# A change to a kernel

A Trainium2 kernel in raw Bass. Each change is traced through the code before it is run; then its result is given, and at the end why.

## The inputs

From the reference program:

~~~python
kernel_name = 'mk_adaln_ffn_d1_seqx_r4_cf9f3c'
_drawn_inputs = setup_inputs
def setup_inputs(seed: int=0):
    np.random.seed(seed)
    _w = jnp.asarray
    def _rec_inputs():
        import jax
        import jax.numpy as jnp
        _rk = jax.random.key(seed)
        x = -0.000125 + 0.9999 * jax.random.normal(jax.random.fold_in(_rk, 1), (128, 64, 256), jnp.float32)
        _lenS = 64 - jax.random.randint(jax.random.fold_in(_rk, 7), (128,), 0, max(1, 64 // 4) + 1, jnp.int32)
        _lenS2 = 64 - jax.random.randint(jax.random.fold_in(_rk, 8), (128,), 0, max(1, 64 // 4) + 1, jnp.int32)
        cond_1024 = 0.00513981 + 1.0024 * jax.random.normal(jax.random.fold_in(_rk, 11), (128, 256), jnp.float32)
        return (x, cond_1024)
    x, cond_1024 = _rec_inputs()
    def _L0_cond_setup():
        import jax, jax.numpy as jnp
        import numpy as np
        IN_FEATURES = 256
        OUT_FEATURES = 256
        BATCH = 32
        SEQ = 256
        EPS = 1e-08
        key = jax.random.key(seed)
        k1, k2, k3 = jax.random.split(key, 3)
        Efou = jax.random.normal(k1, (BATCH, SEQ, IN_FEATURES), dtype=jnp.float32)
        y = jax.random.normal(k2, (BATCH, IN_FEATURES), dtype=jnp.float32)
        weight = jax.random.normal(k3, (IN_FEATURES, OUT_FEATURES), dtype=jnp.float32)
        return {'Efou': Efou, 'y': y, 'weight': weight}
    _L0_cond_all = _L0_cond_setup()
    _L0_cond_in = {k: v for k, v in _L0_cond_all.items() if k in ('weight',)}
    del _L0_cond_all
    def _L0_ffn_setup():
        import jax, jax.numpy as jnp
        import numpy as np
        TOP_K = 2
        CAP_FACTOR = 1.25
        def _gelu(x):
            return 0.5 * x * (1.0 + jnp.tanh(jnp.sqrt(2.0 / jnp.pi) * (x + 0.044715 * x ** 3)))
        key = jax.random.key(seed)
        ks = jax.random.split(key, 6)
        B, S, D, F, E = (4, 512, 256, 1024, 8)
        return {'hidden_states': jax.random.normal(ks[0], (B, S, D), dtype=jnp.float32), 'wr': jax.random.normal(ks[1], (E, D), dtype=jnp.float32) * 0.02, 'w1': jax.random.normal(ks[2], (E, D, F), dtype=jnp.float32) * 0.02, 'b1': jnp.zeros((E, F), dtype=jnp.float32), 'w2': jax.random.normal(ks[3], (E, F, D), dtype=jnp.float32) * 0.02, 'b2': jnp.zeros((E, D), dtype=jnp.float32)}
    _L0_ffn_all = _L0_ffn_setup()
    _L0_ffn_in = {k: v for k, v in _L0_ffn_all.items() if k in ('wr', 'w1', 'b1', 'w2', 'b2')}
    del _L0_ffn_all
    return {'x': x, 'cond_1024': cond_1024, 'L0_cond_weight': _L0_cond_in['weight'], 'L0_ffn_wr': _L0_ffn_in['wr'], 'L0_ffn_w1': _L0_ffn_in['w1'], 'L0_ffn_b1': _L0_ffn_in['b1'], 'L0_ffn_w2': _L0_ffn_in['w2'], 'L0_ffn_b2': _L0_ffn_in['b2']}
def setup_inputs(seed=0):
    import zlib
    import numpy as np
    out = dict(_drawn_inputs(seed))
    spreads = {'L0_ffn_b1': (0.0, 0.305), 'L0_ffn_b2': (0.0, 0.1)}
    factors = {}
    for name, (base, spread) in spreads.items():
        noise = np.random.default_rng([zlib.crc32(name.encode()), seed]).standard_normal(out[name].shape)
        drawn = base * np.exp(spread * noise) if base else spread * noise
        out[name] = jnp.asarray(drawn.astype(out[name].dtype))
    for name, factor in factors.items():
        out[name] = (out[name] * factor).astype(out[name].dtype)
    return out
~~~

## The kernel

This version passes the check below. Parts that the changes do not touch are left out, as marked.

~~~python
from contextlib import ExitStack
import numpy as np
import concourse.bass as bass
from concourse import mybir
F32 = mybir.dt.float32
F32R = mybir.dt.float32r
BF16 = mybir.dt.bfloat16
I32 = mybir.dt.int32
ALU = mybir.AluOpType
ACT = mybir.ActivationFunctionType
AX_X = mybir.AxisListType.X
P = 128
B, S, D = 128, 64, 256
E, F, TOP_K = 8, 1024, 2
T = B * S
CAP = max(8, int(max(1, T * TOP_K // E) * 1.25))
KC = D // P
FC = F // P
EPS = 1e-8
TILES = 4
ROWS = TILES * P
GROUPS = T // ROWS
GB = ROWS // S
SUBS = 2
SLOTS = SUBS * P
BLOCKS = CAP // SLOTS
LEAST = 4
LAG = 3
TILES_E = CAP // P
COLS = E * TILES_E + SUBS
TABLE = P * COLS
RING = 4
OPEN = 2
assert CAP % SLOTS == 0 and ROWS == 512 and T % (4 * ROWS) == 0
WCOLS = KC * F
PIECE = 512
PIECES = 2 * WCOLS // PIECE
PAD = SUBS * P
NO_SLOT = float(1 << 22)
BIG = 3.0e38
def build(nc, x, cond, w, wr_t, w1, b1_t, w2, b2, ident, tri, expert_low, slot_base, token_ids,
          plan_consts, empty_table, out):
    hidden = nc.dram_tensor("hidden", [T + PAD, D], F32, kind="Internal").ap()
    table = nc.dram_tensor("table", [TABLE, 2], I32, kind="Internal").ap()
    x_rows = x.rearrange("b s d -> (b s) d").rearrange("(g j p) d -> g p j d", j=TILES, p=P)
    out_rows = out[0:T, :].rearrange("(g j p) d -> g p j d", j=TILES, p=P)
    hidden_rows = hidden[0:T, :].rearrange("(g j p) d -> g p j d", j=TILES, p=P)
    table_rows = table.rearrange("(p c) v -> p c v", p=P)
    w1_rows = w1.rearrange("e (k p) f -> e p k f", p=P)
    w2_rows = w2.rearrange("e (c p) d -> e p c d", p=P)
    with ExitStack() as ctx:
        def sb(name, shape, dt=F32):
            return ctx.enter_context(nc.sbuf_tensor("sb_" + name, shape, dt))
        def sem(name):
            return ctx.enter_context(nc.semaphore(name))
        bank = [ctx.enter_context(nc.psum_tensor(f"bank{i}", [P, 512], F32)) for i in range(8)]
# ... lines 57 to 60 left out
        low_sb = sb("expert_low", [P, E])
        base_sb = sb("slot_base", [P, E])
        ids_sb = sb("ids", [P, T // P], I32)
        cond_sb = sb("cond", [P, D])
        w_sb = sb("w", [P, KC, D])
        wsq_sb = sb("wsq", [P, KC, D])
        wr_sb = sb("wr", [P, KC, E])
        b1_sb = sb("b1", [P, E * FC])
        b2_sb = sb("b2", [P, E * D])
        warm_sb = sb("warm", [P, 1])
        b1_now = [sb(f"b1_now{u}", [P, FC]) for u in range(2)]
        zero_sb = sb("zero", [P, D])
        plan_sb = sb("plan_consts", [P, BLOCKS + (E + 1) * E])
        steps_e = sb("steps_e", [P, E, BLOCKS])
        count_e = sb("count_e", [P, E + 1])
        sums_e = sb("sums_e", [P, E + 1, E])
# ... lines 77 to 89 left out
        RE = [P, TILES, E]
# ... lines 91 to 97 left out
        before = sb("before", [P, E], BF16)
# ... lines 99 to 123 left out
        XT = KC * SLOTS
        xt_hi = sb("xt_hi", [P, XT], F32R)
        xt_lo = sb("xt_lo", [P, XT], F32R)
        h_raw = [sb(f"h_raw{i}", [P, SLOTS]) for i in range(RING)]
        h_hi = [sb(f"h_hi{i}", [P, SLOTS], F32R) for i in range(RING)]
        h_lo = [sb(f"h_lo{i}", [P, SLOTS], F32R) for i in range(RING)]
        y_sb = [sb(f"y{s}", [P, D]) for s in range(SUBS)]
        first_in = sem("first_in")
# ... lines 132 to 158 left out
        pay_ready = sem("pay_ready")
        pool_paced = sem("pool_paced")
        sp_paced = sem("sp_paced")
        bias_now = sem("bias_now")
        totals_done = sem("totals_done")
        plan_step = sem("plan_step")
        plan_ready = sem("plan_ready")
        first_loaded = sem("first_loaded")
        filled_ready = sem("filled_ready")
        table_loaded = sem("table_loaded")
        gather_listed = sem("gather_listed")
        add_listed = sem("add_listed")
        gathered_first = sem("gathered_first")
        gathered_third = sem("gathered_third")
        gathered = sem("gathered")
        w_hi_done = sem("w_hi_done")
        w_lo_done = sem("w_lo_done")
        xt_hi_done = sem("xt_hi_done")
        xt_ready = sem("xt_ready")
        xt_used = sem("xt_used")
        h_open = sem("h_open")
        gelu_done = sem("gelu_done")
        h_ready = sem("h_ready")
        y_done = sem("y_done")
        y_biased = sem("y_biased")
        y_ready = sem("y_ready")
        CONSTS = 5
        SPLIT_AT = (2, 3, 4, 5)
        assert PIECES == 2 * len(SPLIT_AT) and LEAST > LAG == 3 and BLOCKS < 16
        y_bank = [bank[2], bank[3]]
        h_bank = bank[4:8]
        out_filled = 16 * (SUBS + GROUPS)
        PEEL = 4
        FILLING = GROUPS - 3
        def plan_of(eng, e):
            both = eng.value_load(plan[0:1, bass.ds(e, 1)], min_val=0)
            before = both // 16
            return before, before + both % 16 + LEAST
        def all_blocks(eng, less=0):
            at = less * (E + 1) + E
            return eng.value_load(plan[0:1, at:at + 1], min_val=16 * (E * LEAST - less * LAG)) // 16
        block = ctx.enter_context(nc.Block())
        @block.sync
        def _(sp):
            sp.dma_start(cond_sb[:, :], cond).then_inc(first_in, 16)
            sp.dma_start(ident_sb[:, :], ident).then_inc(first_in, 16)
# ... lines 205 to 208 left out
            for s in range(SUBS):
                rows = slice(T + s * P, T + (s + 1) * P)
                sp.dma_start(hidden[rows, :], zero_sb[:, :]).then_inc(pad_zero, 16)
                sp.dma_start(out[rows, :], zero_sb[:, :]).then_inc(out_written, 16)
            def load_weights(e):
                sp.dma_start(w_raw[:, 0:WCOLS].rearrange("p (k f) -> p k f", k=KC),
                             w1_rows[e, :, :, :]).then_inc(w_loaded, 16)
                sp.dma_start(w_raw[:, WCOLS:2 * WCOLS].rearrange("p (c d) -> p c d", c=FC),
                             w2_rows[e, :, :, :]).then_inc(w_loaded, 16)
            load_weights(0)
            for tile, src in ((plan_sb, plan_consts), (b1_sb, b1_t),
                              (b2_sb, b2.rearrange("e d -> (e d)").partition_broadcast(P))):
                sp.dma_start(tile[:, :], src).then_inc(late_in, 16)
            def stage1(g, u, t, refill=True):
                sp.wait_ge(x_loaded[u], 16 * (t + 1))
                sp.dma_start(out_rows[g, :, :, :], x_sb[u][:, :, :]).then_inc(out_written, 16)
                if refill:
                    sp.wait_ge(out_written, 16 * (g + 1 + SUBS))
                    sp.sem_inc(sp_paced)
                    sp.wait_ge(t_done, g + 1)
                    sp.dma_start(x_sb[u][:, :, :], x_rows[g + 2, :, :, :]).then_inc(x_loaded[u], 16)
# ... lines 230 to 256 left out
        def _(pool):
            pool.wait_ge(table_empty, 16)
            def scatter(g, u, t):
                pool.wait_ge(pay_ready, g + 1)
                pool.sem_inc(pool_paced)
                for j in range(TILES):
                    for c in range(TOP_K):
                        pool.indirect_dma_start(
                            table, bass.IndirectOffsetOnAxis(slots[u][:, c, j:j + 1], axis=0),
                            pay[u][:, c, j, :], None, bounds_check=TABLE - 1, oob_is_err=False,
                        ).then_inc(scattered[u], 16)
            def gather(into=xg, block_ids=gather_ids, landed=gathered):
                for s in range(SUBS):
                    pool.indirect_dma_start(
                        into[:, s, :], None, hidden,
                        bass.IndirectOffsetOnAxis(block_ids[:, s:s + 1], axis=0),
                    ).then_inc(landed, 16)
            def list_block(k, tile):
                ids = table_sb[:, bass.ds(tile, SUBS), 0]
                pool.tensor_copy(gather_ids[:, :], ids)
                pool.tensor_copy(ids_ring[:, bass.ds((k % 4) * SUBS, SUBS)], ids).then_inc(gather_listed, 1)
            def first_blocks(source):
                pool.tensor_copy(ids_ring[:, 0:LAG * SUBS], source[:, 0:LAG * SUBS, 0]).then_inc(gather_listed, LAG)
                pool.wait_ge(gather_listed, LAG)
                gather(xg_first, ids_ring, gathered_first)
                gather(xg, ids_ring[:, SUBS:2 * SUBS])
                gather(xg_third, ids_ring[:, 2 * SUBS:], gathered_third)
# ... lines 284 to 293 left out
            for g in range(GROUPS - 2, GROUPS):
                scatter(g, g % 2, g // 2)
            def add_tile(b, s):
                pool.indirect_dma_start(
                    out, bass.IndirectOffsetOnAxis(add_ids[:, s:s + 1], axis=0),
                    y_sb[s][:, :], None, compute_op=ALU.add,
                ).then_inc(added, 16)
            def adds_landed(b):
                pool.wait_ge(added, b * (16 * SUBS) + 16 * SUBS)
                pool.sem_inc(y_free, SUBS)
            def begin_adds(b):
                pool.wait_ge(y_ready, b * SUBS + 1)
                pool.sem_inc(pool_paced)
                pool.tensor_copy(add_ids[:, :], ids_ring[:, bass.ds((b % 4) * SUBS, SUBS)]).then_inc(add_listed, 1)
                pool.wait_ge(add_listed, b + 1)
                pool.sem_inc(pool_paced)
                add_tile(b, 0)
            def end_adds(b):
                pool.wait_ge(y_ready, b * SUBS + 2)
                pool.sem_inc(pool_paced)
                add_tile(b, 1)
                adds_landed(b)
            def one_block(b, tile):
                k = b + LAG
                begin_adds(b)
                pool.wait_ge(t_done, GROUPS + k)
                pool.sem_inc(pool_paced)
                list_block(k, tile)
                pool.wait_ge(gather_listed, k + 1)
                pool.sem_inc(pool_paced)
                gather()
                end_adds(b)
            with pool.If(is_filled == 0):
                pool.wait_ge(pad_zero, 16 * SUBS)
                for u in range(2):
                    pool.wait_ge(hid_stored[u], 16 * (GROUPS // 2))
# ... lines 330 to 338 left out
            pool.wait_ge(table_loaded, 16)
            pool.sem_inc(y_free, SUBS)
            pool.wait_ge(out_written, out_filled)
            pool.wait_ge(plan_ready, 1)
# ... lines 343 to 345 left out
            with pool.Fori(1, E) as e:
                both = pool.value_load(plan[0:1, bass.ds(e + (E + 1), 1)], min_val=0)
                start = both // 16
                with pool.Fori(start, start + both % 16 + LEAST) as b:
                    one_block(b, e * TILES_E + (b - start) * SUBS)
            rest = all_blocks(pool, less=1)
            one_block(rest, E * TILES_E)
            for i in (1, 2):
                begin_adds(rest + i)
                end_adds(rest + i)
        @block.tensor
        def _(pe):
            def transpose_x(u, count):
                pe.wait_ge(x_loaded[u], count)
                for k in range(KC):
                    for j in range(TILES):
                        mm = pe.transpose(bank[k][:, j * P:(j + 1) * P], x_sb[u][:, j, k * P:(k + 1) * P],
                                          ident_sb[:, :])
                mm.then_inc(t_done, 1)
            pe.wait_ge(first_in, 16 * 3)
            for k in range(KC):
# ... lines 367 to 375 left out
            def positions(g):
                pe.wait_ge(mask_ready, g + 1)
                if isinstance(g, int) and g == FILLING:
                    pe.matmul(bank[7][:, TILES * E:TILES * E + 1], ones_sb[:, :], before[:, 0:1],
                              start=True, stop=True)
                pe.matmul(bank[7][:, 0:TILES * E], tri_sb[:, :], mask[:, :, :].rearrange("p j e -> p (j e)"),
                          start=True, stop=False)
                for j in range(1, TILES):
                    pe.matmul(bank[7][:, j * E:TILES * E], ones_sb[:, :],
                              mask[:, 0:TILES - j, :].rearrange("p j e -> p (j e)"), start=False, stop=False)
                pe.matmul(bank[7][:, 0:TILES * E].rearrange("p (j e) -> p j e", e=E), ones_sb[:, :],
                          before[:, :].unsqueeze(1).to_broadcast(RE), start=False, stop=True).then_inc(pos_done, 1)
            def stage1(g, u, t, more=True):
                pe.wait_ge(xs_ready, KC * (g + 1))
                for o in range(KC):
                    for k in range(KC):
                        mm = pe.matmul(bank[2 + o][:, :], w_sb[:, k, o * P:(o + 1) * P], xs_t[:, k, :],
                                       start=(k == 0), stop=(k == KC - 1))
                    mm.then_inc(m_done, 1)
                if not (isinstance(g, int) and g == 0):
                    positions(g - 1)
                if more:
                    transpose_x(1 - u, 16 * (t + u + 1))
                pe.wait_ge(hid_ready, KC * (g + 1))
                for j in range(TILES):
                    for k in range(KC):
                        mm = pe.matmul(bank[6][:, j * E:(j + 1) * E], hid_t[:, k, j * P:(j + 1) * P],
                                       wr_sb[:, k, :], start=(k == 0), stop=(k == KC - 1))
                mm.then_inc(l_done, 1)
                if not (isinstance(g, int) and g == 0):
                    pe.wait_ge(hid_copied, 2 * g)
                for j in range(TILES):
                    for k in range(KC):
                        mm = pe.transpose(bank[4 + j // 2][:, (j % 2) * D + k * P:(j % 2) * D + (k + 1) * P],
                                          hid_t[:, k, j * P:(j + 1) * P], ident_sb[:, :])
                mm.then_inc(back_done, 1)
            for g in range(2):
                stage1(g, g, 0)
            with pe.Fori(1, GROUPS // 2 - 1) as t:
                for u in range(2):
                    stage1(t * 2 + u, u, t)
            for g in range(GROUPS - 2, GROUPS):
                stage1(g, g % 2, g // 2, more=(g < GROUPS - 1))
            positions(GROUPS - 1)
            for j in range(TILES):
                pe.matmul(bank[6][:, 0:E], ones_sb[:, :], mask[:, j, :], start=(j == 0), stop=False)
            pe.matmul(bank[6][:, 0:E], ones_sb[:, :], before[:, :], start=False, stop=True)\
                .then_inc(totals_done, 1)
            def transpose_block(rows=xg):
                for k in range(KC):
                    for s in range(SUBS):
                        mm = pe.transpose(bank[0][:, k * SLOTS + s * P:k * SLOTS + (s + 1) * P],
                                          rows[:, s, k * P:(k + 1) * P], ident_sb[:, :])
                mm.then_inc(t_done, 1)
            def first_product(u, f):
                h = h_bank[f % RING][:, 0:SLOTS]
                for k in range(KC):
                    cols = slice(k * F + f * P, k * F + (f + 1) * P)
                    rows = slice(k * SLOTS, (k + 1) * SLOTS)
                    pe.matmul(h, w_hi[u][:, cols], xt_hi[:, rows], start=(k == 0), stop=False)
                    pe.matmul(h, w_hi[u][:, cols], xt_lo[:, rows], start=False, stop=False)
                    mm = pe.matmul(h, w_lo[u][:, cols], xt_hi[:, rows], start=False, stop=(k == KC - 1))
                if f == FC - 1:
                    mm.then_inc(xt_used, 1)
                if f < RING:
                    mm.then_inc(h_open, 1)
            def second_product(u, f):
                cols = slice(WCOLS + f * D, WCOLS + (f + 1) * D)
                for s in range(SUBS):
                    hi = h_hi[f % RING][:, s * P:(s + 1) * P]
                    lo = h_lo[f % RING][:, s * P:(s + 1) * P]
                    y = y_bank[s][:, 0:D]
                    pe.matmul(y, hi, w_hi[u][:, cols], start=(f == 0), stop=False)
                    pe.matmul(y, hi, w_lo[u][:, cols], start=False, stop=False)
                    mm = pe.matmul(y, lo, w_hi[u][:, cols], start=False, stop=(f == FC - 1))
                    if f == FC - 1:
                        mm.then_inc(y_done, 1)
                if f < FC - RING:
                    mm.then_inc(h_open, 1)
            def one_block(u, u_next, b, weights=None):
                first_product(u, 2)
                first_product(u, 3)
                pe.wait_ge(gathered, b * (16 * SUBS) + 16 * SUBS)
                transpose_block()
                pe.wait_ge(h_ready, b * FC + 1)
                first_product(u, 4)
                pe.wait_ge(h_ready, b * FC + 2)
                second_product(u, 0)
                first_product(u, 5)
                second_product(u, 1)
                pe.wait_ge(h_ready, b * FC + 4)
                first_product(u, 6)
                second_product(u, 2)
                first_product(u, 7)
                second_product(u, 3)
                pe.wait_ge(h_ready, b * FC + 6)
                second_product(u, 4)
                second_product(u, 5)
                if weights is not None:
                    pe.wait_ge(w_lo_done, weights)
                pe.wait_ge(xt_ready, b + 2)
                first_product(u_next, 0)
                pe.wait_ge(h_ready, b * FC + 8)
                second_product(u, 6)
                first_product(u_next, 1)
                second_product(u, 7)
            pe.wait_ge(gathered_first, 16 * SUBS)
            transpose_block(xg_first)
            pe.wait_ge(w_lo_done, PIECES)
            pe.wait_ge(xt_ready, 1)
            for f in range(OPEN):
                first_product(0, f)
            pe.wait_ge(plan_ready, 1)
            with pe.Fori(0, E // 2) as pair:
                for u in range(2):
                    start, end = plan_of(pe, pair * 2 + u)
                    with pe.Fori(start, end - 1) as b:
                        one_block(u, u, b)
                    one_block(u, 1 - u, end - 1, PIECES * (pair * 2 + u + 2))
        @block.scalar
        def _(act):
            act.dma_start(x_sb[0][:, :, :], x_rows[0, :, :, :]).then_inc(x_loaded[0], 16)
            act.dma_start(wr_sb[:, :, :], wr_t.rearrange("(k p) e -> p k e", p=P)).then_inc(const_in, 16)
            for tile, src in ((low_sb, expert_low), (tri_f, tri), (base_sb, slot_base), (ids_sb, token_ids)):
                act.dma_start(tile[:, :], src).then_inc(const_in, 16)
            act.wait_ge(set_dve, 7)
            act.activation(root_t[:, :], var_t[:, :], ACT.Sqrt).then_inc(set_act, 1)
            def split_piece(u, i, n_loaded):
                if i == 0:
                    act.wait_ge(w_loaded, n_loaded)
                cols = slice(i * PIECE, (i + 1) * PIECE)
                act.copy(w_hi[u][:, cols], w_raw[:, cols]).then_inc(w_hi_done, 1)
            for i in range(PIECES):
                split_piece(0, i, 32)
            def stage1(g, u, t):
                act.wait_ge(back_done, g + 1)
                if not (isinstance(t, int) and t == 0):
                    act.wait_ge(hid_stored[u], 16 * t)
                for h in range(2):
                    act.copy(hid_sb[u][:, 2 * h:2 * h + 2, :].rearrange("p j d -> p (j d)"),
                             bank[4 + h][:, :]).then_inc(hid_copied, 1)
                act.wait_ge(hid_copied, 2 * (g + 1))
                act.dma_start(hidden_rows[g, :, :, :], hid_sb[u][:, :, :]).then_inc(hid_stored[u], 16)
                act.wait_ge(gap_ready, g + 1)
                act.activation(ratio[:, :], gap[:, :], ACT.Exp).then_inc(ratio_ready, 1)
            for g in range(2):
                stage1(g, g, 0)
            with act.Fori(1, GROUPS // 2) as t:
                for u in range(2):
                    stage1(t * 2 + u, u, t)
            def split_rows():
                act.copy(xt_hi[:, :], bank[0][:, :]).then_inc(xt_hi_done, 1)
            act.wait_ge(late_in, 16 * 3)
            act.activation(warm_sb[:, :], zero_sb[:, 0:1], ACT.Gelu_apprx_tanh)
            act.wait_ge(t_done, GROUPS + 1)
            split_rows()
            act.wait_ge(plan_ready, 1)
            def gelu(u, b, f):
                act.wait_ge(h_open, b * FC + (f + 1))
                for h in (h_raw, h_hi):
                    ins = act.activation(h[f % RING][:, :], h_bank[f % RING][:, 0:SLOTS], ACT.Gelu_apprx_tanh,
                                         bias=b1_now[u][:, f:f + 1])
                ins.then_inc(gelu_done, 1)
            def one_block(u, e, b, piece0):
                for f in range(FC):
                    gelu(u, b, f)
                    if f == 6:
                        act.wait_ge(xt_used, b + 1)
                        split_rows()
                    if piece0 is not None and f in SPLIT_AT:
                        split_piece(1 - u, piece0 + SPLIT_AT.index(f), 32 * (e + 2))
            with act.Fori(0, E // 2) as pair:
                for u in range(2):
                    e = pair * 2 + u
                    act.copy(b1_now[u][:, :], b1_sb[:, bass.ds(e * FC, FC)]).then_inc(bias_now, 1)
                    act.wait_ge(bias_now, e + 1)
                    start, end = plan_of(act, e)
                    for j in range(2):
                        one_block(u, e, start + j, j * len(SPLIT_AT))
                    with act.Fori(start + 2, end) as b:
                        one_block(u, e, b, None)
            n_all = all_blocks(act)
            for f in range(2):
                gelu(0, n_all, f)
        @block.vector
        def _(dve):
            def by_batch(tile, k, g):
                return tile[:, k, bass.ds(g * GB, GB)].unsqueeze(2).to_broadcast([P, GB, S])
            def scale_x(g):
                dve.wait_ge(t_done, g + 1)
                for k in range(KC):
                    dve.tensor_tensor(xs_t[:, k, :].rearrange("p (b s) -> p b s", s=S),
                                      bank[k][:, :].rearrange("p (b s) -> p b s", s=S),
                                      by_batch(ys_t, k, g), ALU.mult).then_inc(xs_ready, 1)
            dve.memset(zero_sb[:, :], 0.0).then_inc(set_dve, 1)
            dve.memset(ones_sb[:, :], 1.0)
            dve.memset(before[:, :], 0.0)
            dve.wait_ge(first_in, 16 * 3)
            scale = 1.0 / float(np.sqrt(np.float32(D)))
            dve.tensor_tensor(wsq_sb[:, :, :], w_sb[:, :, :], w_sb[:, :, :], ALU.mult).then_inc(set_dve, 1)
            dve.wait_ge(set_pe, 1)
            ys_flat = ys_t[:, :, :].rearrange("p k b -> p (k b)")
            ysq_flat = ysq_t[:, :, :].rearrange("p k b -> p (k b)")
            d_flat = d_t[:, :, :].rearrange("p k b -> p (k b)")
            dve.tensor_scalar(ys_flat, bank[7][:, 0:KC * B], scale, None, ALU.mult).then_inc(set_dve, 1)
            dve.wait_ge(set_dve, 3)
            dve.tensor_tensor(ysq_flat, ys_flat, ys_flat, ALU.mult).then_inc(set_dve, 3)
            scale_x(0)
            dve.wait_ge(set_pe, 2)
            dve.tensor_scalar(var_t[:, :], bank[6][:, 0:KC * B], EPS, None, ALU.add).then_inc(set_dve, 1)
            dve.wait_ge(set_act, 1)
            dve.reciprocal(root_t[:, :], root_t[:, :]).then_inc(set_dve, 1)
# ... lines 588 to 591 left out
            dve.wait_ge(set_dve, 10)
            dve.tensor_scalar(tmp_t[:, :], tmp_t[:, :], -0.5, 1.5, ALU.mult, ALU.add).then_inc(set_dve, 1)
            dve.wait_ge(set_dve, 11)
            dve.tensor_tensor(d_flat, tmp_t[:, :], root_t[:, :], ALU.mult).then_inc(set_dve, 1)
            dve.wait_ge(set_dve, 12)
            def split_piece(u, i, count):
                cols = slice(i * PIECE, (i + 1) * PIECE)
                dve.wait_ge(w_hi_done, count)
                dve.tensor_tensor(w_lo[u][:, cols], w_raw[:, cols], w_hi[u][:, cols].bitcast(F32),
                                  ALU.subtract).then_inc(w_lo_done, 1)
            dve.wait_ge(const_in, 16 * CONSTS)
            dve.tensor_copy(tri_sb[:, :], tri_f[:, :]).then_inc(set_dve, 1)
            STEPS = 20
            low3 = low_sb[:, :].unsqueeze(1).to_broadcast(RE)
            base3 = base_sb[:, :].unsqueeze(1).to_broadcast(RE)
            def over_e(a):
                return a.unsqueeze(2).to_broadcast(RE)
            SPLIT_GROUPS = (0, GROUPS - 1)
            def scale_hidden(g):
                for o in range(KC):
                    dve.wait_ge(m_done, KC * g + (o + 1))
                    dve.tensor_tensor(hid_t[:, o, :].rearrange("p (b s) -> p b s", s=S),
                                      bank[2 + o][:, :].rearrange("p (b s) -> p b s", s=S),
                                      by_batch(d_t, o, g), ALU.mult).then_inc(hid_ready, 1)
            def route(g, u, t, choose=True, list_last=True):
                count = [0]
                def mark(ins):
                    count[0] += 1
                    ins.then_inc(step, 1)
                    return count[0]
                def after(n):
                    dve.wait_ge(step, g * STEPS + n)
                def whole(make, *args):
                    with nc.allow_low_precision(reason="whole numbers below 2**24"):
                        return make(*args)
                def begin_list():
# ... lines 628 to 643 left out
                    if choose:
                        after(k)
                        dve.tensor_tensor(before[:, :], before[:, :], of_group[:, :], ALU.add).then_inc(counted, 1)
                    if not (isinstance(t, int) and t == 0):
                        dve.wait_ge(scattered[u], (16 * TOP_K * TILES) * t)
# ... lines 649 to 684 left out
                if list_last:
                    after(n)
                    whole(dve.scalar_tensor_tensor, slots[u][:, :, :], low_bits[:, :, :], float(COLS),
                          high_bits[:, :, :], ALU.mult, ALU.add).then_inc(pay_ready, 1)
                if not choose:
                    return
# ... lines 691 to 700 left out
                one = mark(dve.tensor_tensor(hit[:, :, :], rest[:, :, :], over_e(top[:, 1, :]), ALU.is_equal))
                dve.tensor_tensor(gap[:, :], top[:, 1, :], top[:, 0, :], ALU.subtract).then_inc(gap_ready, 1)
                after(one)
                one = mark(dve.tensor_tensor(hit[:, :, :], hit[:, :, :], low3, ALU.mult))
# ... lines 705 to 708 left out
                after(one)
                ins = dve.tensor_tensor(mask[:, :, :], first[:, :, :], second[:, :, :], ALU.add)
                if STEPS > count[0]:
                    dve.sem_inc(step, STEPS - count[0])
                ins.then_inc(mask_ready, 1)
            def stage1(g, u, t, more=True):
                scale_hidden(g)
                if more:
                    scale_x(g + 1)
                route(g, 1 - u, t - 1 + u, list_last=not (isinstance(g, int) and g == 0))
            for g in range(PEEL):
                stage1(g, g % 2, g // 2)
# ... lines 721 to 727 left out
            dve.wait_ge(totals_done, 1)
            dve.tensor_tensor(steps_e[:, :, :], bank[6][:, 0:E].unsqueeze(2).to_broadcast([P, E, BLOCKS]),
                              plan_sb[:, 0:BLOCKS].unsqueeze(1).to_broadcast([P, E, BLOCKS]),
                              ALU.is_gt).then_inc(plan_step, 1)
            dve.wait_ge(plan_step, 1)
            dve.tensor_reduce(count_e[:, 0:E], steps_e[:, :, :], AX_X, ALU.add)
            dve.memset(count_e[:, E:E + 1], 0.0).then_inc(plan_step, 1)
            dve.wait_ge(plan_step, 2)
            dve.tensor_scalar(count_e[:, 0:E], count_e[:, 0:E], float(LEAST), None, ALU.max).then_inc(plan_step, 1)
            dve.wait_ge(plan_step, 3)
            dve.tensor_tensor(sums_e[:, :, :], count_e[:, 0:E].unsqueeze(1).to_broadcast([P, E + 1, E]),
                              plan_sb[:, BLOCKS:].rearrange("p (a e) -> p a e", e=E),
                              ALU.mult).then_inc(plan_step, 1)
            dve.wait_ge(plan_step, 4)
            dve.tensor_reduce(before_e[:, :], sums_e[:, :, :], AX_X, ALU.add).then_inc(plan_step, 1)
            dve.tensor_scalar(count_e[:, 0:E], count_e[:, 0:E], -float(LEAST), None, ALU.add).then_inc(plan_step, 1)
            dve.wait_ge(plan_step, 6)
            with nc.allow_low_precision(reason="whole numbers below 2**24"):
                dve.scalar_tensor_tensor(plan[:, 0:E + 1], before_e[:, :], 16.0, count_e[:, :], ALU.mult, ALU.add)
                dve.scalar_tensor_tensor(plan_f[:, :], before_e[:, :], 16.0, count_e[:, :],
                                         ALU.mult, ALU.add).then_inc(plan_step, 1)
                dve.wait_ge(plan_step, 7)
                dve.tensor_scalar(plan[:, E + 1:], plan_f[:, :], -16.0 * LAG, None, ALU.add).then_inc(plan_ready, 1)
            def split_rows(b):
                dve.wait_ge(xt_hi_done, b + 1)
                dve.tensor_tensor(xt_lo[:, :], bank[0][:, :], xt_hi[:, :].bitcast(F32), ALU.subtract).then_inc(xt_ready, 1)
            def split_chunk(b, f):
                dve.wait_ge(gelu_done, b * FC + (f + 1))
                dve.tensor_tensor(h_lo[f % RING][:, :], h_raw[f % RING][:, :],
                                  h_hi[f % RING][:, :].bitcast(F32), ALU.subtract).then_inc(h_ready, 1)
            for i in range(len(SPLIT_GROUPS), PIECES):
                split_piece(0, i, i + 1)
            split_rows(0)
            dve.wait_ge(plan_ready, 1)
            for f in range(2):
                split_chunk(0, f)
            def one_block(u, e, b, tile, piece0):
                for f in range(2, FC):
                    split_chunk(b, f)
                    if f == 6:
                        split_rows(b + 1)
                    if piece0 is not None and f in SPLIT_AT:
                        i = piece0 + SPLIT_AT.index(f)
                        split_piece(1 - u, i, PIECES * (e + 1) + (i + 1))
                split_chunk(b + 1, 0)
                for s in range(SUBS):
                    dve.wait_ge(y_free, b * SUBS + (s + 1))
                    dve.wait_ge(y_done, b * SUBS + (s + 1))
                    dve.tensor_tensor(y_sb[s][:, :], y_bank[s][:, 0:D], b2_sb[:, bass.ds(e * D, D)],
                                      ALU.add).then_inc(y_biased, 1)
                split_chunk(b + 1, 1)
                dve.wait_ge(table_loaded, 16)
                for s in range(SUBS):
                    dve.wait_ge(y_biased, b * SUBS + (s + 1))
                    dve.tensor_scalar(y_sb[s][:, :], y_sb[s][:, :],
                                      table_sb.bitcast(F32)[:, bass.ds(tile + s, 1), 1],
                                      None, ALU.mult).then_inc(y_ready, 1)
            with dve.Fori(0, E // 2) as pair:
                for u in range(2):
                    e = pair * 2 + u
                    start, end = plan_of(dve, e)
                    for j in range(2):
                        one_block(u, e, start + j, e * TILES_E + j * SUBS, j * len(SPLIT_AT))
                    with dve.Fori(start + 2, end) as b:
                        one_block(u, e, b, e * TILES_E + (b - start) * SUBS, None)
def constants():
    p = np.arange(P)
    empty = np.zeros((TABLE, 2), np.int32)
    empty[:, 0] = T + np.arange(TABLE) // COLS + P * (np.arange(TABLE) % COLS % SUBS)
    more_than = np.arange(BLOCKS) * SLOTS
    earlier = np.arange(E)[None, :] < np.arange(E + 1)[:, None]
    return {
        "ident": np.eye(P, dtype=np.float32),
        "tri": (p[:, None] <= p[None, :]).astype(np.float32),
        "expert_low": np.tile(np.arange(E, dtype=np.float32) - E, (P, 1)),
        "slot_base": np.tile(np.arange(E, dtype=np.float32) * CAP - 1, (P, 1)),
        "token_ids": (np.arange(T // P, dtype=np.int32)[None, :] * P + p[:, None].astype(np.int32)),
        "plan_consts": np.tile(np.concatenate([more_than, earlier.ravel()]).astype(np.float32), (P, 1)),
        "empty_table": empty,
    }
def kernel(x, cond_1024, L0_cond_weight, L0_ffn_wr, L0_ffn_w1, L0_ffn_b1, L0_ffn_w2, L0_ffn_b2):
    import concourse.bacc as bacc
    from concourse.bass_utils import run_bass_kernel_spmd
    arrays = {
        "x": x,
        "cond": cond_1024,
        "w": L0_cond_weight,
        "wr_t": np.asarray(L0_ffn_wr).T,
        "w1": L0_ffn_w1,
        "b1_t": np.asarray(L0_ffn_b1).reshape(E, FC, P).transpose(2, 0, 1).reshape(P, E * FC),
        "w2": L0_ffn_w2,
        "b2": L0_ffn_b2,
        **constants(),
    }
    arrays = {f"in_{k}": np.ascontiguousarray(v) for k, v in arrays.items()}
    nc = bacc.Bacc("TRN2", target_bir_lowering=False, num_devices=1)
    args = [nc.dram_tensor(k, v.shape, mybir.dt.from_np(v.dtype), kind="ExternalInput").ap()
            for k, v in arrays.items()]
    out = nc.dram_tensor("out_rows", (T + PAD, D), F32, kind="ExternalOutput").ap()
# ... lines 827 to 830 left out
~~~

## The check

Each version is built for the chip and then run in the instruction-level simulator with its race detector on. The run must end, and the outputs must be finite and agree with the reference within bounds. A version can fail by a data race, a semaphore race, a deadlock, NaN or inf, wrong values, a read of memory that it has not written, or a refusal by the build. The simulator fills memory that was never written with NaN and refuses most reads of bytes that still belong to an earlier tile. The race detector takes semaphore waits and drains, with what follows from them, as order. Queue order serves between TensorE's matmuls and transposes, except in the row-tile case below; on another engine it does not order a compute instruction's write after an earlier compute instruction's read, whatever the distance. It also counts as data races, when nothing orders them, two engines on one PSUM bank and 32-partition quadrant, reads included; two matmuls from different row tiles of one tiling mode into one bank and quadrant; and two Pool instructions in which different Q7 cores both read or both write the same 16 partitions, the cores being counted from each operand's start partition. A wait on an engine's compute instruction covers its earlier compute instructions. Most reads of SBUF or PSUM bytes last written under another tensor's name are refused, padding included.

## Change 1, to the kernel above

~~~diff
--- before.py
+++ after.py
@@ -21,17 +21,18 @@
 ROWS = TILES * P
 GROUPS = T // ROWS
 GB = ROWS // S
-SUBS = 2
+SUBS = 3
 SLOTS = SUBS * P
-BLOCKS = CAP // SLOTS
+BLOCKS = -(-CAP // SLOTS)
 LEAST = 4
 LAG = 3
-TILES_E = CAP // P
+TILES_E = BLOCKS * SUBS
 COLS = E * TILES_E + SUBS
 TABLE = P * COLS
 RING = 4
+H_BANKS = 3
 OPEN = 2
-assert CAP % SLOTS == 0 and ROWS == 512 and T % (4 * ROWS) == 0
+assert ROWS == 512 and T % (4 * ROWS) == 0
 WCOLS = KC * F
 PIECE = 512
 PIECES = 2 * WCOLS // PIECE
@@ -175,18 +176,18 @@
         w_lo_done = sem("w_lo_done")
         xt_hi_done = sem("xt_hi_done")
         xt_ready = sem("xt_ready")
-        xt_used = sem("xt_used")
         h_open = sem("h_open")
         gelu_done = sem("gelu_done")
         h_ready = sem("h_ready")
         y_done = sem("y_done")
-        y_biased = sem("y_biased")
+        y_read = sem("y_read")
         y_ready = sem("y_ready")
         CONSTS = 5
         SPLIT_AT = (2, 3, 4, 5)
         assert PIECES == 2 * len(SPLIT_AT) and LEAST > LAG == 3 and BLOCKS < 16
-        y_bank = [bank[2], bank[3]]
-        h_bank = bank[4:8]
+        x_bank = [bank[0], bank[1]]
+        y_bank = [bank[2], bank[3], bank[6]]
+        h_bank = [bank[4], bank[5], bank[7]]
         out_filled = 16 * (SUBS + GROUPS)
         PEEL = 4
         FILLING = GROUPS - 3
@@ -309,9 +310,10 @@
                 pool.sem_inc(pool_paced)
                 add_tile(b, 0)
             def end_adds(b):
-                pool.wait_ge(y_ready, b * SUBS + 2)
-                pool.sem_inc(pool_paced)
-                add_tile(b, 1)
+                for s in range(1, SUBS):
+                    pool.wait_ge(y_ready, b * SUBS + (s + 1))
+                    pool.sem_inc(pool_paced)
+                    add_tile(b, s)
                 adds_landed(b)
             def one_block(b, tile):
                 k = b + LAG
@@ -424,21 +426,18 @@
             def transpose_block(rows=xg):
                 for k in range(KC):
                     for s in range(SUBS):
-                        mm = pe.transpose(bank[0][:, k * SLOTS + s * P:k * SLOTS + (s + 1) * P],
+                        mm = pe.transpose(x_bank[k][:, s * P:(s + 1) * P],
                                           rows[:, s, k * P:(k + 1) * P], ident_sb[:, :])
                 mm.then_inc(t_done, 1)
             def first_product(u, f):
-                h = h_bank[f % RING][:, 0:SLOTS]
+                h = h_bank[f % H_BANKS][:, 0:SLOTS]
                 for k in range(KC):
                     cols = slice(k * F + f * P, k * F + (f + 1) * P)
                     rows = slice(k * SLOTS, (k + 1) * SLOTS)
                     pe.matmul(h, w_hi[u][:, cols], xt_hi[:, rows], start=(k == 0), stop=False)
                     pe.matmul(h, w_hi[u][:, cols], xt_lo[:, rows], start=False, stop=False)
                     mm = pe.matmul(h, w_lo[u][:, cols], xt_hi[:, rows], start=False, stop=(k == KC - 1))
-                if f == FC - 1:
-                    mm.then_inc(xt_used, 1)
-                if f < RING:
-                    mm.then_inc(h_open, 1)
+                mm.then_inc(h_open, 1)
             def second_product(u, f):
                 cols = slice(WCOLS + f * D, WCOLS + (f + 1) * D)
                 for s in range(SUBS):
@@ -450,39 +449,41 @@
                     mm = pe.matmul(y, lo, w_hi[u][:, cols], start=False, stop=(f == FC - 1))
                     if f == FC - 1:
                         mm.then_inc(y_done, 1)
-                if f < FC - RING:
-                    mm.then_inc(h_open, 1)
+            def bank_read(b, f):
+                pe.wait_ge(gelu_done, b * FC + (f + 1))
+            def chunk_split(b, f):
+                pe.wait_ge(h_ready, b * FC + (f + 1))
             def one_block(u, u_next, b, weights=None):
                 first_product(u, 2)
-                first_product(u, 3)
                 pe.wait_ge(gathered, b * (16 * SUBS) + 16 * SUBS)
                 transpose_block()
-                pe.wait_ge(h_ready, b * FC + 1)
-                first_product(u, 4)
-                pe.wait_ge(h_ready, b * FC + 2)
+                bank_read(b, 0)
+                first_product(u, 3)
+                pe.wait_ge(y_read, b * SUBS + SUBS)
+                chunk_split(b, 0)
                 second_product(u, 0)
-                first_product(u, 5)
-                second_product(u, 1)
-                pe.wait_ge(h_ready, b * FC + 4)
-                first_product(u, 6)
-                second_product(u, 2)
-                first_product(u, 7)
-                second_product(u, 3)
-                pe.wait_ge(h_ready, b * FC + 6)
-                second_product(u, 4)
-                second_product(u, 5)
+                for f in range(4, FC):
+                    bank_read(b, f - 3)
+                    first_product(u, f)
+                    chunk_split(b, f - 3)
+                    second_product(u, f - 3)
+                chunk_split(b, FC - 3)
+                second_product(u, FC - 3)
                 if weights is not None:
                     pe.wait_ge(w_lo_done, weights)
-                pe.wait_ge(xt_ready, b + 2)
+                pe.wait_ge(xt_ready, b * KC + 2 * KC)
+                bank_read(b, FC - 2)
                 first_product(u_next, 0)
-                pe.wait_ge(h_ready, b * FC + 8)
-                second_product(u, 6)
+                chunk_split(b, FC - 2)
+                second_product(u, FC - 2)
+                bank_read(b, FC - 1)
                 first_product(u_next, 1)
-                second_product(u, 7)
+                chunk_split(b, FC - 1)
+                second_product(u, FC - 1)
             pe.wait_ge(gathered_first, 16 * SUBS)
             transpose_block(xg_first)
             pe.wait_ge(w_lo_done, PIECES)
-            pe.wait_ge(xt_ready, 1)
+            pe.wait_ge(xt_ready, KC)
             for f in range(OPEN):
                 first_product(0, f)
             pe.wait_ge(plan_ready, 1)
@@ -524,7 +525,8 @@
                 for u in range(2):
                     stage1(t * 2 + u, u, t)
             def split_rows():
-                act.copy(xt_hi[:, :], bank[0][:, :]).then_inc(xt_hi_done, 1)
+                for k in range(KC):
+                    act.copy(xt_hi[:, k * SLOTS:(k + 1) * SLOTS], x_bank[k][:, 0:SLOTS]).then_inc(xt_hi_done, 1)
             act.wait_ge(late_in, 16 * 3)
             act.activation(warm_sb[:, :], zero_sb[:, 0:1], ACT.Gelu_apprx_tanh)
             act.wait_ge(t_done, GROUPS + 1)
@@ -533,14 +535,14 @@
             def gelu(u, b, f):
                 act.wait_ge(h_open, b * FC + (f + 1))
                 for h in (h_raw, h_hi):
-                    ins = act.activation(h[f % RING][:, :], h_bank[f % RING][:, 0:SLOTS], ACT.Gelu_apprx_tanh,
+                    ins = act.activation(h[f % RING][:, :], h_bank[f % H_BANKS][:, 0:SLOTS], ACT.Gelu_apprx_tanh,
                                          bias=b1_now[u][:, f:f + 1])
                 ins.then_inc(gelu_done, 1)
             def one_block(u, e, b, piece0):
                 for f in range(FC):
                     gelu(u, b, f)
                     if f == 6:
-                        act.wait_ge(xt_used, b + 1)
+                        act.wait_ge(h_open, b * FC + FC)
                         split_rows()
                     if piece0 is not None and f in SPLIT_AT:
                         split_piece(1 - u, piece0 + SPLIT_AT.index(f), 32 * (e + 2))
@@ -749,8 +751,11 @@
                 dve.wait_ge(plan_step, 7)
                 dve.tensor_scalar(plan[:, E + 1:], plan_f[:, :], -16.0 * LAG, None, ALU.add).then_inc(plan_ready, 1)
             def split_rows(b):
-                dve.wait_ge(xt_hi_done, b + 1)
-                dve.tensor_tensor(xt_lo[:, :], bank[0][:, :], xt_hi[:, :].bitcast(F32), ALU.subtract).then_inc(xt_ready, 1)
+                for k in range(KC):
+                    rows = slice(k * SLOTS, (k + 1) * SLOTS)
+                    dve.wait_ge(xt_hi_done, b * KC + (k + 1))
+                    dve.tensor_tensor(xt_lo[:, rows], x_bank[k][:, 0:SLOTS], xt_hi[:, rows].bitcast(F32),
+                                      ALU.subtract).then_inc(xt_ready, 1)
             def split_chunk(b, f):
                 dve.wait_ge(gelu_done, b * FC + (f + 1))
                 dve.tensor_tensor(h_lo[f % RING][:, :], h_raw[f % RING][:, :],
@@ -758,6 +763,7 @@
             for i in range(len(SPLIT_GROUPS), PIECES):
                 split_piece(0, i, i + 1)
             split_rows(0)
+            dve.sem_inc(y_read, SUBS)
             dve.wait_ge(plan_ready, 1)
             for f in range(2):
                 split_chunk(0, f)
@@ -774,11 +780,11 @@
                     dve.wait_ge(y_free, b * SUBS + (s + 1))
                     dve.wait_ge(y_done, b * SUBS + (s + 1))
                     dve.tensor_tensor(y_sb[s][:, :], y_bank[s][:, 0:D], b2_sb[:, bass.ds(e * D, D)],
-                                      ALU.add).then_inc(y_biased, 1)
+                                      ALU.add).then_inc(y_read, 1)
                 split_chunk(b + 1, 1)
                 dve.wait_ge(table_loaded, 16)
                 for s in range(SUBS):
-                    dve.wait_ge(y_biased, b * SUBS + (s + 1))
+                    dve.wait_ge(y_read, b * SUBS + (SUBS + s + 1))
                     dve.tensor_scalar(y_sb[s][:, :], y_sb[s][:, :],
                                       table_sb.bitcast(F32)[:, bass.ds(tile + s, 1), 1],
                                       None, ALU.mult).then_inc(y_ready, 1)
@@ -800,7 +806,7 @@
         "ident": np.eye(P, dtype=np.float32),
         "tri": (p[:, None] <= p[None, :]).astype(np.float32),
         "expert_low": np.tile(np.arange(E, dtype=np.float32) - E, (P, 1)),
-        "slot_base": np.tile(np.arange(E, dtype=np.float32) * CAP - 1, (P, 1)),
+        "slot_base": np.tile(np.arange(E, dtype=np.float32) * (TILES_E * P) - 1, (P, 1)),
         "token_ids": (np.arange(T // P, dtype=np.int32)[None, :] * P + p[:, None].astype(np.int32)),
         "plan_consts": np.tile(np.concatenate([more_than, earlier.ravel()]).astype(np.float32), (P, 1)),
         "empty_table": empty,
~~~

### Trace

1. Hunks in order.
   - Constants: SUBS 3, SLOTS 384, BLOCKS rounded up, TILES_E = BLOCKS * SUBS, new H_BANKS 3, divisibility assert dropped.
   - Semaphores: `xt_used` and `y_biased` go, `y_read` comes.
   - Banks: x in 0 and 1, y in 2, 3 and 6, h in 4, 5 and 7.
   - `end_adds` loops over s = 1, 2.
   - `transpose_block` writes one bank per k.
   - `first_product` uses `f % H_BANKS` and always increments `h_open`; `second_product` no longer does.
   - PE `one_block` is reordered with `bank_read`, `chunk_split` and a `y_read` wait.
   - ACT and DVE `split_rows` run per k; `gelu` uses three banks; `xt_used` wait becomes `h_open`.
   - DVE pre-increments `y_read` by 3 and increments it on the bias add.
   - `slot_base` steps by TILES_E * P.

2. Sizes. T = 8192, CAP = 2560, BLOCKS = ceil(2560/384) = 7, TILES_E = 21, COLS = 171, TABLE = 21888. An expert has 2688 slots, at least CAP. Its columns start at 21e, and its last block ends at column 21e + 21. The extra block at `E * TILES_E` takes columns 168 to 170. The largest table index is 127 * 171 + 170 = 21887, which the bounds check allows. `more_than` is 0, 384, ..., 2304, so a count above 2304 gives 7 blocks, at least LEAST and below 16. The capacity comparison is in the omitted part of `route`.

3. Padding ids: `T + p + P*(col % COLS % SUBS)`. Since 21e and 168 are multiples of 3, the three tiles of one block get different pad rows, and partitions differ inside a tile. PAD is 384, and the SP loop zeroes three row groups in both `hidden` and `out`. One block's adds therefore name distinct rows, and `adds_landed` waits for 48(b+1) before the next block.

4. PSUM shapes. One h output is 384 fp32, 1536 bytes, inside a 2 KiB bank. Each x bank holds three 128-column transposes, 1536 bytes. y takes 256 columns in a bank of its own, so each `start` clears only its own group. Operands stay F32R, with TensorE writing and ACT or DVE reading, which the Trainium skill's PSUM page allows.

5. Hand-over of banks from the first stage.
   - Banks 0 and 1 were last read by `scale_x(15)`; PE waits `xs_ready` 32 in its last `stage1`.
   - Banks 4 and 5 were read by the ACT copies into `hid_sb`. `first_product(0, 0)` waits `xt_ready` 2, which DVE reaches only after `xt_hi_done`, issued by ACT after those copies.
   - Bank 7 is first used at f = 2, and bank 6 at `second_product(u, 0)`. Both come after `plan_ready`, behind DVE's read of `bank[6][:, 0:E]` and its earlier position reads.
   
   No old reader remains.

6. Does an h bank get overwritten while ACT reads it? f = 3 reuses bank 4 after f = 0: `bank_read(b, 0)` precedes it. f = 4..7 wait for f - 3 = 1..4. Next block's f = 0 follows f = 6 in bank 4: `bank_read(b, 6)`. Next f = 1 follows f = 7 in bank 5: `bank_read(b, 7)`. Next f = 2 follows f = 5 in bank 7, covered by gelu_done 8b+8. The increment sits on the second of the two activations, so both reads are covered.

7. The removed `h_open` increments used to guard the four-deep h ring. Does gelu(f) overwrite h_hi or h_raw of f - 4 too early? `h_open` now reaches 8b+f+1 at first_product(f). second_product(0) precedes first_product(4); iteration 4 runs second_product(1) before first_product(5); iteration 6 runs second_product(3) before first_product(7). For the next block, second_product(4) and (5) precede its f = 0 and 1, and (6) and (7) precede its f = 2 and 3. The Trainium skill's TensorE page has matmuls completing in program order, so the wait covers these readers. PE has also waited `h_ready` for the same chunk, which covers DVE's read of h_raw.

8. `xt_used` removal: ACT waits `h_open` 8b+8, which is first_product(b, 7), the last reader of xt for block b. The transposes for b+1 were issued before f = 3, so they are complete too. For b = 0 the value is 8, and next f = 0 cannot raise it earlier. DVE waits 2b+1 and 2b+2 on `xt_hi_done`; PE wants `xt_ready` 2b+4, equal to the initial 2 plus 2 per block. ACT reading bank 1 may overlap DVE reading bank 0, but those are different banks. The next transposes follow that `xt_ready` wait, so both readers have left.

9. Cycle check at the block's end. ACT after gelu(6) needs first_product(7), whose preconditions are gelu(4) and h_ready of chunk 3; both are earlier. Then DVE passes `split_rows(b+1)`, PE gets `xt_ready` and issues next f = 0, and `bank_read(b, 7)` follows ACT's gelu(7). DVE's `split_chunk(b+1, 0)` needs only next f = 0. ACT's weight pieces at f = 2..5 follow `h_open` 8b+3, behind all products of the previous expert. The chain advances.

10. `y_read`. Start value 3; block b takes it to 3b+6. PE in block b waits 3b+3: for b = 0 the pre-increment, for b = 1 all three reads of block 0. DVE waits 3b+3+s+1 before scaling tile s, exactly that tile's add. No bias add can increment before the pre-increment, since it needs `y_done`, produced behind PE's wait at 3. Thus no wait can be met by another increment.

11. Can the new y wait lock with Pool? DVE's adds for block b-1 need `y_free` 3b, given once adds of b-2 have landed. Pool's one_block(b-2) waits `t_done` GROUPS + b + 1, raised by the transposes in PE's one_block(b-1), which precede PE's wait in block b. Its `y_ready` waits 3(b-2)+1, +2, +3 come from DVE work already passed. No cycle. At the end, the three peeled blocks repeat the same counts.

12. Names and space. h tiles grow 6 KiB, xt 2 KiB, y 1 KiB, the gathers about 3 KiB, so growth is small. Declarations of xg, ids_ring, table_sb and the first-block test are left out; the printed uses index them by SUBS. ids_ring needs 12 columns, and ring offsets `(k % 4) * SUBS` reach 9 to 11.

13. Weighing: the riskiest new access is the h bank and ring reuse with three banks against four tiles. `bank_read` closes the bank side, and the in-order position of second_product(f-4) before first_product(f) closes the ring side. The y bank reuse is closed by `y_read`. What remains is an omitted line that might hold a fixed two. The forecast is a pass.

Verdict before the run: it passes the check (chance of passing: 83 in 100).

### Result

The version passed the check. It also gave the right result on a Trainium2 chip.

## Why change 1 passed

A near version deadlocked:

~~~text
DeadlockException: Deadlock detected!
simulate(): machine quiescent with 7 timeline(s) still parked — deadlock:
  Core 0: PL waits for an instruction of its own.
  The program has branches, so an instruction said to be still to come may never run.
  Core 0: PL is stuck at I-486 (EventSemaphore, just after kernel.py:298): added (Sem116) is 32 and must be >= 48. PL I-432 (DMACopy, kernel.py:298) adds 16 on each pass of its loop, and PL is stuck in that loop at I-486; 9 more instructions would add to it.
[cut]
~~~

From that version to this one:

~~~diff
--- before.py
+++ after.py
@@ -311,7 +311,8 @@
                 add_tile(b, 0)
             def end_adds(b):
-                pool.wait_ge(y_ready, b * SUBS + 2)
-                pool.sem_inc(pool_paced)
-                add_tile(b, 1)
+                for s in range(1, SUBS):
+                    pool.wait_ge(y_ready, b * SUBS + (s + 1))
+                    pool.sem_inc(pool_paced)
+                    add_tile(b, s)
                 adds_landed(b)
             def one_block(b, tile):
~~~

The easiest place to break is the scatter-add count. `adds_landed` waits `b * (16 * SUBS) + 16 * SUBS`, so with SUBS 3 each block must raise `added` by 48. One `add_tile` raises it by 16, and `begin_adds` issues only tile 0. The new loop `for s in range(1, SUBS)` in `end_adds` issues tiles 1 and 2, giving 16 + 16 + 16 = 48.

The near version kept the single `add_tile(b, 1)`. Its message shows the result: `added (Sem116) is 32 and must be >= 48`, with PL parked on its own adds. Those are the values of block 0: two adds issued, three awaited. Pool can issue no later add until that wait passes, so the "9 more instructions" that would add cannot run. The rule comes from the code's own count, and the message confirms it.

The loop also makes each add wait for `b * SUBS + (s + 1)` on `y_ready`, so tile 2 is added only after its scaling. The kernel before the change was protected by its constant: with SUBS 2, tiles 0 and 1 gave the 32 it waited for.

Bank and ring reuse hold by `bank_read`, `chunk_split`, the in-order position of second_product(f-4) before first_product(f) and the `y_read` wait, as traced.

The trace in hindsight. The forecast rested mainly on steps 6, 7 and 10, which close the three-bank h rotation, the four-tile ring and the y banks; their counts hold on recount.

The place the near version broke was only brushed. Step 1 lists the `end_adds` loop, step 3 gives the wait 48(b+1), and step 11 gives the three `y_ready` waits. No step adds up the three increments of 16 that meet 48.

Steps 2, 3 and 12 leaned partly on left-out lines: the capacity test and slot layout, the pad addressing, and the declarations of `xg`, `ids_ring` and `table_sb`. Step 13's doubt about an omitted fixed two is settled, by the check and by the right result on the chip.

To carry over. When a change raises a tile count that a semaphore wait is computed from, count the increments issued per block against that wait, and look for a hand-unrolled tile that still assumes the old count.
